# A change to a kernel

A Trainium2 kernel in raw Bass. Each change is traced through the code before it is run; then its result is given, and at the end why.

## The inputs

From the reference program:

~~~python
kernel_name = 'mk_cond_seq_d4_seqx_r4_28f910'
~~~

The reference program's inputs, by name, type and shape:

~~~text
x: float32 [64, 64, 512]
itok_B_1_2: int32 [64]
itok_B_17_1546: int32 [64]
_lenS: int32 [64]
L0_cond_W_down: float32 [3, 512, 256]
L0_cond_b_down: float32 [3, 256]
L0_cond_W_up: float32 [3, 256, 512]
L0_cond_b_up: float32 [3, 512]
L0_cond_gamma: float32 [3, 512]
L0_cond_beta: float32 [3, 512]
L1_cond_Wq: float32 [512, 512]
L1_cond_Wk: float32 [512, 512]
L1_cond_Wv: float32 [512, 512]
L1_cond_Wp: float32 [512, 512]
L1_cond_bp: float32 [512]
L1_cond_cW1: float32 [512, 2048]
L1_cond_cb1: float32 [2048]
L1_cond_cW2: float32 [2048, 512]
L1_cond_cb2: float32 [512]
L1_cond_mW1: float32 [1024, 2048]
L1_cond_mb1: float32 [2048]
L1_cond_mW2: float32 [2048, 512]
L1_cond_mb2: float32 [512]
L2_cond_W_down: float32 [3, 512, 256]
L2_cond_b_down: float32 [3, 256]
L2_cond_W_up: float32 [3, 256, 512]
L2_cond_b_up: float32 [3, 512]
L2_cond_gamma: float32 [3, 512]
L2_cond_beta: float32 [3, 512]
L3_cond_W_down: float32 [3, 512, 256]
L3_cond_b_down: float32 [3, 256]
L3_cond_W_up: float32 [3, 256, 512]
L3_cond_b_up: float32 [3, 512]
L3_cond_ln_w: float32 [3, 512]
L3_cond_ln_b: float32 [3, 512]
~~~

## The kernel

This version passes the check below. Parts that the changes do not touch are left out, as marked.

~~~python
from contextlib import ExitStack
import concourse.bass as bass
from concourse import mybir
F32 = mybir.dt.float32
F32R = mybir.dt.float32r
I32 = mybir.dt.int32
ALU = mybir.AluOpType
ACT = mybir.ActivationFunctionType
AX = mybir.AxisListType.X
P = 128
NSEQ = 64
LEN = 64
D = 512
KD = D // P
BN = 256
KB = BN // P
ROLES = 3
HID = 4 * D
CH = HID // D
GS = 8
NG = NSEQ // GS + ROLES - 1
SLOTS = NG * GS
GT = GS * LEN // P
SROWS = LEN // GT
NROWS = NSEQ * SROWS
SB = 4
SBT = NSEQ * LEN // SB
TT = SBT // P
NH = SBT // 512
HT = TT // NH
XP = 4
XT = TT // XP
SEQ_SB = NSEQ // SB
LN_EPS = 1e-5
SCALE = float(D) ** -0.5
WROW = KD * BN + KB * D + KB
def product(pe, out, terms):
    last = None
    for i, ((lh, ll), (rh, rl)) in enumerate(terms):
        pe.matmul(out, lh, rh, start=(i == 0), stop=False)
        pe.matmul(out, lh, rl, start=False, stop=False)
        last = pe.matmul(out, ll, rh, start=False, stop=(i == len(terms) - 1))
    return last
def route(nc, consts, roles, codes, cb2):
    tab_src, tab_dst, tab_row, target_bias, ident = consts
    with ExitStack() as ctx:
        def sb(name, shape, dt=F32):
            return ctx.enter_context(nc.sbuf_tensor(name, shape, dt))
        def sem(name):
            return ctx.enter_context(nc.semaphore(name))
# ... lines 51 to 55 left out
        before = sb("before", [NSEQ, NSEQ])
# ... lines 57 to 78 left out
        ps_rank = ctx.enter_context(nc.psum_tensor("ps_rank", [NSEQ, 512], F32))
        ps_slot = ctx.enter_context(nc.psum_tensor("ps_slot", [P, 512], F32))
# ... lines 81 to 87 left out
        def _(sp):
            sp.dma_start(role_i[:], roles).then_inc(small_in, 16)
            sp.dma_start(codes_i[:], codes.broadcast_to([P, NSEQ])).then_inc(small_in, 16)
            sp.dma_start(cb2_sb[:], cb2).then_inc(small_in, 16)
# ... lines 92 to 158 left out
        def _(pe):
            pe.wait_ge(made, 11)
            pe.wait_ge(dve, 3)
            pe.matmul(ps_rank[:, 0:ROLES], before[:], onehot[:], start=True, stop=True)
            pe.matmul(ps_rank[:, ROLES:2 * ROLES], ones[:], onehot[:], start=True, stop=True)\
                .then_inc(ranks, 1)
            pe.wait_ge(dve, 19)
            for n in range(NG):
                last = pe.matmul(ps_slot[:, n:n + 1], at_row[:, n * GS:(n + 1) * GS, :].rearrange("b s r -> b (s r)"),
                                 ones[:, 0:1], start=True, stop=True)
            last.then_inc(slots, 1)
def ffn_layers(nc, tag, consts, layers, src, mid, dst, w_packed, rows_packed, w_raw, fold=None):
    tab_src, tab_dst, tab_row, _, ident = consts
    NL = len(layers)
    NJ = NG * NL
    NX = NG if NL > 1 else 6
    NB = ROLES * NL
    HALF = GT // 2
    with ExitStack() as ctx:
        spare = nc.sbuf_base - 4 * (5 * KD * D + 8)
        place = [(nc.sbuf_base + 127) // 128 * 128]
        def sb(name, shape, dt=F32, at=None):
            size = 1
            for n in shape[1:]:
                size *= n
            if at is None:
                unit = 512 if 4 * size >= 512 else 32
                at = (place[0] + unit - 1) // unit * unit
                place[0] = at + 4 * size
            return nc.alloc_sbuf_tensor_at(f"{tag}_{name}", shape, dt, offset=at)
        def pair(name, shape, dt=F32):
            return [sb(f"{name}{u}", shape, dt) for u in range(2)]
        def sem(name):
            return ctx.enter_context(nc.semaphore(f"{tag}_{name}"))
        IN_SPARE = 5 if NL > 1 else 0
        x = [sb(f"x{i}", [P, GT, D], at=spare + 4 * GT * D * i if i < IN_SPARE else None) for i in range(NX)]
        xT_hi = sb("xT_hi", [P, KD, 512], F32R)
        xT_lo = sb("xT_lo", [P, KD, 512], F32R)
        wd_hi = pair("wd_hi", [P, KD, BN], F32R)
        wd_lo = pair("wd_lo", [P, KD, BN], F32R)
        wu_hi = pair("wu_hi", [P, KB, D], F32R)
        wu_lo = pair("wu_lo", [P, KB, D], F32R)
        h_hi = pair("h_hi", [P, KB, 512], F32R)
        h_lo = pair("h_lo", [P, KB, 512], F32R)
        gain = pair("gain", [P, 2, D])
        up_rows = sb("up_rows", [P, NB * D], F32R)
        raw_rows = sb("raw_rows", [P, NB * D])
        pick = sb("pick", [P, P], F32R)
        src_row = [sb(f"src_row{g}", [P, 1], I32) for g in range(NG)]
        dst_row = [sb(f"dst_row{g}", [P, 1], I32) for g in range(NG)]
        bias_down = pair("bias_down", [P, KB])
        stats = sb("stats", [P, GT, 6])
        mean_var = sb("mean_var", [P, GT, 2])
        var_eps = pair("var_eps", [P, GT])
        neg_mean = pair("neg_mean", [P, GT])
        power = sb("power", [P, GT])
        rstd = pair("rstd", [P, GT])
        shift = pair("shift", [P, GT])
        turned = [ctx.enter_context(nc.psum_tensor(f"{tag}_turned{i}", [P, HALF, KD * P], F32)) for i in range(2)]
        bank_D = [ctx.enter_context(nc.psum_tensor(f"{tag}_down{i}", [P, 512], F32)) for i in range(KB)]
        bank_U = [ctx.enter_context(nc.psum_tensor(f"{tag}_up{i}", [P, 512], F32)) for i in range(2)]
        x_in = [sem(f"x_in{u}") for u in range(2)]
        stored = [sem(f"stored{u}") for u in range(2)]
        w_in = [sem(f"w_in{u}") for u in range(2)]
        gain_in = [sem(f"gain_in{u}") for u in range(2)]
        rows_in = sem("rows_in")
        pick_made = sem("pick_made")
        rows_zeroed = sem("rows_zeroed")
        rows_hi = sem("rows_hi")
        rows_lo = sem("rows_lo")
        row_ready = sem("row_ready")
        out_row_ready = sem("out_row_ready")
        const_ready = sem("const_ready")
        tr_done = sem("tr_done")
        xhi_done = sem("xhi_done")
        xlo_done = sem("xlo_done")
        wdhi_done = sem("wdhi_done")
        wdlo_done = sem("wdlo_done")
        wuhi_done = sem("wuhi_done")
        wulo_done = sem("wulo_done")
        down_done = sem("down_done")
        gelu_done = sem("gelu_done")
        hhi_done = sem("hhi_done")
# ... lines 242 to 246 left out
        moments_done = sem("moments_done")
        rstd_done = sem("rstd_done")
        norm_done = sem("norm_done")
        mul_done = sem("mul_done")
        add_done = sem("add_done")
        last_mul = sem("last_mul")
        last_add = sem("last_add")
        fold_mm = sem("fold_mm")
        block = ctx.enter_context(nc.Block())
        @block.sync
        def _(sp):
            def row_of(j):
                at = layers[j // NG] * NG + j % NG
                return sp.value_load(tab_row[0:1, at:at + 1], min_val=0, max_val=3 * ROLES - 1)
            def load_weights(j):
                if j >= 2:
                    sp.wait_ge(wdhi_done, 2 * (j - 2) + 2)
                    sp.wait_ge(wdlo_done, j - 1)
                    sp.wait_ge(wulo_done, j - 1)
                sp.dma_start(w_raw[j % 2][:], w_packed[bass.ds(row_of(j), 1)].rearrange("a p n -> (a p) n"))\
                  .then_inc(w_in[j % 2], 16)
            def load_gain(j):
                if j >= 2:
                    sp.wait_ge(add_done, 2 * (j - 2) + 2)
                sp.dma_start(gain[j % 2][:].rearrange("p a n -> p (a n)"),
                             rows_packed[bass.ds(row_of(j), 1), 1:3, :].rearrange("r a n -> r (a n)").broadcast_to([P, 2 * D]))\
                  .then_inc(gain_in[j % 2], 16)
            load_weights(0)
            sp.wait_ge(rows_zeroed, 1)
            for p in (0, 32):
                sp.dma_start(raw_rows[p:p + 1, :].rearrange("p (r n) -> p r n", r=NB),
                             rows_packed[layers[0] * ROLES:layers[0] * ROLES + NB, 0:1, :].rearrange("r a n -> a r n"))\
                  .then_inc(rows_in, 16)
            load_weights(1)
            ahead = (1, 2, 3, NJ - 2, NJ - 1)
            for j in range(NJ):
                if j + 2 < NJ:
                    load_weights(j + 2)
                load_gain(j)
                if fold and j in ahead:
                    to, of, loaded = fold[0][ahead.index(j)]
                    sp.dma_start(to, of).then_inc(loaded, 16)
        @block.tensor
        def _(pe):
            def transposes(j):
                if j < NG:
                    pe.wait_ge(x_in[j % 2], 16 * (j // 2 + 1))
                else:
                    pe.wait_ge(add_done, 2 * (j - NG) + 2)
                if j:
                    pe.wait_ge(xlo_done, 2 * j)
                for t in range(GT):
                    for k in range(KD):
                        last = pe.transpose(turned[t // HALF][:, t % HALF, k * P:(k + 1) * P],
                                            x[j % NX][:, t, k * P:(k + 1) * P], ident[:])
                    if t % HALF == HALF - 1:
                        last.then_inc(tr_done, 1)
            def down(j):
                u = j % 2
                pe.wait_ge(xlo_done, 2 * j + 2)
                pe.wait_ge(wdlo_done, j + 1)
                for m in range(KB):
                    if j:
                        pe.wait_ge(hlo_done, KB * (j - 1) + m + 1)
                    ms = slice(m * P, (m + 1) * P)
                    product(pe, bank_D[m][:], [((wd_hi[u][:, k, ms], wd_lo[u][:, k, ms]),
                                                (xT_hi[:, k, :], xT_lo[:, k, :])) for k in range(KD)])\
                        .then_inc(down_done, 1)
            def up(j):
                u = j % 2
                at = layers[j // NG] * NG + j % NG
                row = pe.value_load(tab_row[0:1, at:at + 1], min_val=layers[0] * ROLES, max_val=layers[0] * ROLES + NB - 1)
                own = up_rows[:, bass.ds(row * D - layers[0] * ROLES * D, D)]
                pe.wait_ge(hlo_done, KB * j + KB)
                pe.wait_ge(wulo_done, j + 1)
                if j == 0:
                    pe.wait_ge(rows_lo, 1)
                    pe.wait_ge(pick_made, 2)
                for t in range(GT):
                    if j or t >= 2:
                        pe.wait_ge(y_done, GT * j + t - 1)
                    ts = slice(t * P, (t + 1) * P)
                    pe.matmul(bank_U[t % 2][:], pick[:], own, start=True, stop=False)
                    for k in range(KB):
                        pe.matmul(bank_U[t % 2][:], h_hi[u][:, k, ts], wu_hi[u][:, k, :], start=False, stop=False)
                        pe.matmul(bank_U[t % 2][:], h_hi[u][:, k, ts], wu_lo[u][:, k, :], start=False, stop=False)
                        last = pe.matmul(bank_U[t % 2][:], h_lo[u][:, k, ts], wu_hi[u][:, k, :],
                                         start=False, stop=(k == KB - 1))
                    last.then_inc(up_done, 1)
            def fold_tiles(f, tiles):
                _, pairs, fold_in, raw_in = fold
                left, right = pairs[f]
                pe.wait_ge(fold_in[f], 32)
                for m in tiles:
                    if f:
                        pe.wait_ge(raw_in[0], 16 // KD * (m + 1))
                    for k in range(KD):
                        last = pe.matmul(turned[m // HALF][:, m % HALF, :], left[:, k * D + m * P:k * D + (m + 1) * P],
                                         right[:, k * D:(k + 1) * D], start=(k == 0), stop=(k == KD - 1))
                    last.then_inc(fold_mm, 1)
            transposes(0)
            for j in range(NJ):
                down(j)
                if j + 1 < NJ:
                    transposes(j + 1)
                elif fold:
                    fold_tiles(0, range(KD // 2))
                if j:
                    up(j - 1)
                if fold and j == NJ - 1:
                    fold_tiles(0, range(KD // 2, KD))
            up(NJ - 1)
            if fold:
                fold_tiles(1, range(KD))
        @block.scalar
        def _(act):
            def split_down(j):
                u = j % 2
                act.wait_ge(w_in[u], 16 * (j // 2 + 1))
                if j >= 2:
                    act.wait_ge(down_done, KB * (j - 2) + KB)
                act.activation(wd_hi[u][:].rearrange("p k n -> p (k n)"), w_raw[u][:, 0:KD * BN], ACT.Copy).then_inc(wdhi_done, 1)
                act.activation(bias_down[u][:], w_raw[u][:, KD * BN + KB * D:WROW], ACT.Copy).then_inc(wdhi_done, 1)
            def split_up(j):
                u = j % 2
                if j >= 2:
                    act.wait_ge(up_done, GT * (j - 2) + GT)
                act.activation(wu_hi[u][:].rearrange("p k n -> p (k n)"),
                               w_raw[u][:, KD * BN:KD * BN + KB * D], ACT.Copy).then_inc(wuhi_done, 1)
            def transposed_hi(j):
                for i in range(2):
                    act.wait_ge(tr_done, 2 * j + i + 1)
                    cs = slice(i * HALF * P, (i + 1) * HALF * P)
                    act.activation(xT_hi[:, :, cs].rearrange("p k (i t) -> p i k t", i=HALF),
                                   turned[i][:].rearrange("p i (k t) -> p i k t", k=KD), ACT.Copy).then_inc(xhi_done, 1)
            def gelu(j):
                act.wait_ge(wdhi_done, 2 * j + 2)
                for m in range(KB):
                    act.wait_ge(down_done, KB * j + m + 1)
                    act.activation(bank_D[m][:], bank_D[m][:], ACT.Gelu, bias=bias_down[j % 2][:, m:m + 1]).then_inc(gelu_done, 1)
                    act.wait_ge(gelu_done, KB * j + m + 1)
                    act.activation(h_hi[j % 2][:, m, :], bank_D[m][:], ACT.Copy).then_inc(hhi_done, 1)
            def norm(j):
                act.wait_ge(rstd_done, 2 * j + 2)
                for t in range(GT):
                    act.activation(x[j % NX][:, t, :], x[j % NX][:, t, :], ACT.Identity,
                                   scale=rstd[j % 2][:, t:t + 1], bias=shift[j % 2][:, t:t + 1]).then_inc(norm_done, 1)
            def folded(f):
                for m in range(KD):
                    act.wait_ge(fold_mm, KD * f + m + 1)
                    act.activation(w_raw[f][:, m * D:(m + 1) * D], turned[m // HALF][:, m % HALF, :], ACT.Copy)\
                       .then_inc(fold[3][f], 16 // KD)
            split_down(0)
            act.wait_ge(rows_in, 32)
            act.wait_ge(rows_zeroed, 2)
            act.activation(up_rows[0:64, :], raw_rows[0:64, :], ACT.Copy).then_inc(rows_hi, 1)
            transposed_hi(0)
            for j in range(NJ):
                split_up(j)
                gelu(j)
                if j + 1 < NJ:
                    split_down(j + 1)
                    transposed_hi(j + 1)
                if j >= 2:
                    norm(j - 2)
            norm(NJ - 2)
            if fold:
                act.wait_ge(wdlo_done, NJ)
                act.wait_ge(wulo_done, NJ)
                folded(0)
            norm(NJ - 1)
            if fold:
                folded(1)
        @block.vector
        def _(v):
            def split_down(j):
                u = j % 2
                v.wait_ge(wdhi_done, 2 * j + 1)
                v.tensor_tensor(wd_lo[u][:].rearrange("p k n -> p (k n)"), w_raw[u][:, 0:KD * BN],
                                wd_hi[u][:].bitcast(F32).rearrange("p k n -> p (k n)"), ALU.subtract).then_inc(wdlo_done, 1)
            def split_up(j):
                u = j % 2
                v.wait_ge(wuhi_done, j + 1)
                v.tensor_tensor(wu_lo[u][:].rearrange("p k n -> p (k n)"), w_raw[u][:, KD * BN:KD * BN + KB * D],
                                wu_hi[u][:].bitcast(F32).rearrange("p k n -> p (k n)"), ALU.subtract).then_inc(wulo_done, 1)
            def transposed_lo(j, i):
                v.wait_ge(xhi_done, 2 * j + i + 1)
                cs = slice(i * HALF * P, (i + 1) * HALF * P)
                v.tensor_tensor(xT_lo[:, :, cs].rearrange("p k (i t) -> p i k t", i=HALF),
                                turned[i][:].rearrange("p i (k t) -> p i k t", k=KD),
                                xT_hi[:, :, cs].bitcast(F32).rearrange("p k (i t) -> p i k t", i=HALF),
                                ALU.subtract).then_inc(xlo_done, 1)
            def hidden_lo(j, m):
                v.wait_ge(hhi_done, KB * j + m + 1)
                v.tensor_tensor(h_lo[j % 2][:, m, :], bank_D[m][:], h_hi[j % 2][:, m, :].bitcast(F32),
                                ALU.subtract).then_inc(hlo_done, 1)
            def residual(j, t):
                v.wait_ge(up_done, GT * j + t + 1)
                v.tensor_tensor(x[j % NX][:, t, :], bank_U[t % 2][:], x[j % NX][:, t, :], ALU.add).then_inc(y_done, 1)
            def statistics(j, t):
                v.wait_ge(y_done, GT * j + t + 1)
                v.bn_stats(stats[:, t, :], x[j % NX][:, t, :]).then_inc(bn_done, 1)
            def aggregate(j):
                u = j % 2
                for t in range(GT):
                    v.wait_ge(bn_done, GT * j + t + 1)
                    v.bn_aggr(mean_var[:, t, :], stats[:, t, :]).then_inc(aggr_done, 1)
                if j >= 2:
                    v.wait_ge(rstd_done, 2 * (j - 2) + 2)
                v.wait_ge(aggr_done, GT * j + GT)
                v.tensor_scalar(var_eps[u][:], mean_var[:, :, 1], LN_EPS, None, ALU.add).then_inc(moments_done, 1)
                v.tensor_scalar(neg_mean[u][:], mean_var[:, :, 0], -1.0, None, ALU.mult).then_inc(moments_done, 1)
            split_down(0)
            v.wait_ge(rows_hi, 1)
            v.tensor_tensor(up_rows[32:33, :], raw_rows[32:33, :], up_rows[32:33, :].bitcast(F32), ALU.subtract)\
             .then_inc(rows_lo, 1)
            for i in range(2):
                transposed_lo(0, i)
            for j in range(NJ):
                split_up(j)
                hidden_lo(j, 0)
                if j + 1 < NJ:
                    split_down(j + 1)
                hidden_lo(j, 1)
                if j + 1 < NJ:
                    transposed_lo(j + 1, 0)
                if j:
                    residual(j - 1, 0)
                if j + 1 < NJ:
                    transposed_lo(j + 1, 1)
                if j:
                    residual(j - 1, 1)
                    statistics(j - 1, 0)
                    residual(j - 1, 2)
                    statistics(j - 1, 1)
                    residual(j - 1, 3)
                    statistics(j - 1, 2)
                    statistics(j - 1, 3)
                    aggregate(j - 1)
            j = NJ - 1
            for t in range(GT):
                residual(j, t)
                statistics(j, t)
            aggregate(j)
            v.wait_ge(gain_in[j % 2], 16 * (j // 2 + 1))
            for t in range(GT):
                v.wait_ge(norm_done, GT * j + t + 1)
                v.tensor_tensor(x[j % NX][:, t, :], x[j % NX][:, t, :], gain[j % 2][:, 0, :], ALU.mult).then_inc(last_mul, 1)
                if t:
                    v.wait_ge(last_mul, t)
                    v.tensor_tensor(x[j % NX][:, t - 1, :], x[j % NX][:, t - 1, :], gain[j % 2][:, 1, :], ALU.add).then_inc(last_add, 1)
            v.wait_ge(last_mul, GT)
            v.tensor_tensor(x[j % NX][:, GT - 1, :], x[j % NX][:, GT - 1, :], gain[j % 2][:, 1, :], ALU.add).then_inc(last_add, 1)
        @block.gpsimd
        def _(pool):
            def rstd_shift(j):
                u = j % 2
                pool.wait_ge(moments_done, 2 * j + 2)
                pool.tensor_tensor(rstd[u][:], var_eps[u][:], power[:], ALU.pow).then_inc(rstd_done, 1)
                pool.wait_ge(rstd_done, 2 * j + 1)
                pool.tensor_tensor(shift[u][:], neg_mean[u][:], rstd[u][:], ALU.mult).then_inc(rstd_done, 1)
            def gain_shift(j):
                u = j % 2
                pool.wait_ge(gain_in[u], 16 * (j // 2 + 1))
                for i in range(2):
                    ts = slice(i * HALF, (i + 1) * HALF)
                    pool.wait_ge(norm_done, GT * j + (i + 1) * HALF)
                    pool.tensor_tensor(x[j % NX][:, ts, :], x[j % NX][:, ts, :],
                                       gain[u][:, 0:1, :].broadcast_to([P, HALF, D]), ALU.mult).then_inc(mul_done, 1)
                for i in range(2):
                    ts = slice(i * HALF, (i + 1) * HALF)
                    pool.wait_ge(mul_done, 2 * j + i + 1)
                    pool.tensor_tensor(x[j % NX][:, ts, :], x[j % NX][:, ts, :],
                                       gain[u][:, 1:2, :].broadcast_to([P, HALF, D]), ALU.add).then_inc(add_done, 1)
            def gather(j):
                pool.tensor_copy(src_row[j][:], tab_src[:, j:j + 1]).then_inc(row_ready, 1)
                if j >= 2:
                    pool.wait_ge(tr_done, 2 * (j - 2) + 2)
                if j >= NX:
                    pool.wait_ge(stored[j % 2], 16 * ((j - NX) // 2 + 1))
                pool.wait_ge(row_ready, j + 1)
                pool.indirect_dma_start(out=x[j % NX][:].rearrange("p t n -> p (t n)"), out_offset=None, in_=src,
                                        in_offset=bass.IndirectOffsetOnAxis(ap=src_row[j][:], axis=0))\
                    .then_inc(x_in[j % 2], 16)
            def scatter(j):
                g = j % NG
                pool.tensor_copy(dst_row[g][:], tab_dst[:, NG + g:NG + g + 1]).then_inc(out_row_ready, 1)
                if j == NJ - 1:
                    pool.wait_ge(last_add, GT)
                else:
                    pool.wait_ge(add_done, 2 * j + 2)
                pool.wait_ge(out_row_ready, g + 1)
                pool.indirect_dma_start(out=dst, out_offset=bass.IndirectOffsetOnAxis(ap=dst_row[g][:], axis=0),
                                        in_=x[j % NX][:].rearrange("p t n -> p (t n)"), in_offset=None)\
                    .then_inc(stored[g % 2], 16)
            pool.memset(raw_rows[:], 0.0).then_inc(rows_zeroed, 1)
            pool.memset(up_rows[:].bitcast(F32), 0.0).then_inc(rows_zeroed, 1)
            pool.wait_ge(rows_zeroed, 2)
            gather(0)
            gather(1)
            pool.memset(power[:], -0.5).then_inc(const_ready, 1)
            pool.memset(pick[:].bitcast(F32), 0.0).then_inc(const_ready, 1)
            pool.wait_ge(const_ready, 2)
            for i, p in enumerate((0, 32)):
                pool.memset(pick[p:p + 1, :].bitcast(F32), 1.0).then_inc(pick_made, 1)
                pool.wait_ge(pick_made, i + 1)
            for j in range(NJ):
                if j + 2 < NG:
                    gather(j + 2)
                if j >= 2:
                    rstd_shift(j - 2)
                    gain_shift(j - 2)
                    if j - 2 >= NJ - NG:
                        scatter(j - 2)
            rstd_shift(NJ - 2)
            gain_shift(NJ - 2)
            scatter(NJ - 2)
            rstd_shift(NJ - 1)
            scatter(NJ - 1)
            for u in range(2):
                pool.wait_ge(stored[u], 16 * (NG // 2))
def core_layer(nc, consts, early, units_a, units_b, units_c, fold_m, fold_v, bias_cols, src, dst):
    _, _, _, target_bias, ident = consts
    w_rows, first_c, places, raw_in = early
    w_raw = [w[:, 0:KD * D] for w in w_rows]
    NA, NBU, NC = 2 * CH + 1, 2 * CH + 1, CH
    TILES = KD * NH
    HTILES = 2 * CH * TILES
    with ExitStack() as ctx:
        place = [nc.sbuf_base]
        def sb(name, shape, dt=F32, at=None):
            size = 1
            for x in shape[1:]:
                size *= x
            if at is None:
                unit = 512 if 4 * size >= 2048 else 32
                at = (place[0] + unit - 1) // unit * unit
                place[0] = at + 4 * size
                where[name] = at
            return nc.alloc_sbuf_tensor_at(name, shape, dt, offset=at)
        where = {}
        def sem(name):
            return ctx.enter_context(nc.semaphore(name))
# ... lines 590 to 597 left out
        h_hi = sb("h_hi", [P, KD, SBT], F32R)
        h_lo = sb("h_lo", [P, KD, SBT], F32R)
# ... lines 600 to 612 left out
        bias = sb("bias_cols", [P, 2 * HID // P + 2 * KD])
        cb1, mb1 = bias[:, 0:HID // P], bias[:, HID // P:2 * HID // P]
        bp, mb2 = bias[:, 2 * HID // P:2 * HID // P + KD], bias[:, 2 * HID // P + KD:]
        bank = [ctx.enter_context(nc.psum_tensor(f"bank{i}", [P, 512], F32)) for i in range(8)]
        x_in = [sem(f"x_in{i}") for i in range(XP)]
        bias_in = sem("bias_in")
# ... lines 619 to 621 left out
        tr_done = sem("tr_done")
        xraw_done = sem("xraw_done")
        xhi_done = sem("xhi_done")
        xlo_done = sem("xlo_done")
# ... lines 626 to 645 left out
        gelu_done = sem("gelu_done")
        hhi_done = sem("hhi_done")
# ... lines 648 to 656 left out
        met = sem("met")
        def settled(eng):
            eng.sem_inc(met, 1)
        def cols(n):
            return slice(n * 512, (n + 1) * 512)
# ... lines 662 to 949 left out
                def hidden_lo(c):
                    for q in range(TILES):
                        n, j = q % NH, q // NH
                        v.wait_ge(hhi_done, HTILES * s + TILES * c + q + 1)
                        v.tensor_tensor(h_lo[:, j, cols(n)], g[q % 2][:], h_hi[:, j, cols(n)].bitcast(F32),
                                        ALU.subtract).then_inc(hlo_done, 1)
# ... lines 956 to 996 left out
        def _(pool):
            pool.memset(probs[:], 0.0).then_inc(zeroed, 1)
            with pool.Fori(0, SB) as s:
                pool.wait_ge(av_mm, TT * s + TT)
                for m in range(KD):
                    pool.tensor_copy(cms[:, m, :].rearrange("p (b l) -> p b l", l=LEN),
                                     target_bias[:, m, bass.ds(s * SEQ_SB, SEQ_SB)]
                                     .rearrange("p (b a) -> p b a", a=1).broadcast_to([P, SEQ_SB, LEN]))\
                        .then_inc(init_done, 1)
# ... lines 1006 to 1013 left out
def build(nc, x, roles, codes, cb2, wqT, wkT, wvT, wp, w_packed, rows_packed,
          units_a, units_b, units_c, bias_cols, out):
    def scratch(name, shape):
        return nc.dram_tensor(name, shape, F32, kind="Internal").ap()
# ... lines 1018 to 1022 left out
    with ExitStack() as ctx:
        def sb(name, shape, dt=F32):
            return ctx.enter_context(nc.sbuf_tensor(name, shape, dt))
        consts = (sb("tab_src", [P, 2 * NG], I32), sb("tab_dst", [P, 2 * NG], I32), sb("tab_row", [1, 3 * NG], I32),
                  sb("target_bias", [P, KD, NSEQ]), sb("ident", [P, P]))
        route(nc, consts, roles, codes, cb2)
        w_raw = [sb(f"w_raw{i}", [P, WROW]) for i in range(2)]
# ... lines 1030 to 1034 left out
        raw_in = [ctx.enter_context(nc.semaphore(f"raw_in{i}")) for i in range(2)]
        fold_in = [ctx.enter_context(nc.semaphore(f"fold_in{i}")) for i in range(2)]
# ... lines 1037 to 1044 left out
def kernel(x, itok_B_1_2, itok_B_17_1546, _lenS,
# ... lines 1046 to 1053 left out
    def both(*arrays):
        return np.concatenate([np.asarray(a) for a in arrays])
# ... lines 1056 to 1061 left out
    w_packed = np.concatenate([packed_linear(w_down), packed_linear(w_up),
                               np.stack([column_tiles(b) for b in b_down])], axis=-1)
# ... lines 1064 to 1082 left out
    for name, a in host.items():
        arrays[f"in_{name}"] = np.ascontiguousarray(a)
        args[name] = nc.dram_tensor(f"in_{name}", a.shape, mybir.dt.from_np(a.dtype), kind="ExternalInput").ap()
    out = nc.dram_tensor("out_rows", (NROWS + NG * P, GT * D), F32, kind="ExternalOutput").ap()
# ... lines 1087 to 1090 left out
~~~

## The check

Each version is built for the chip and then run in the instruction-level simulator with its race detector on. The run must end, and the outputs must be finite and agree with the reference within bounds. A version can fail by a data race, a semaphore race, a deadlock, NaN or inf, wrong values, a read of memory that it has not written, or a refusal by the build. The simulator fills memory that was never written with NaN and refuses most reads of bytes that still belong to an earlier tile.

## Change 1, to the kernel above

~~~diff
--- before.py
+++ after.py
@@ -174,6 +174,7 @@
     NX = NG if NL > 1 else 6
     NB = ROLES * NL
     HALF = GT // 2
+    DOWN = KD * BN
     with ExitStack() as ctx:
         spare = nc.sbuf_base - 4 * (5 * KD * D + 8)
         place = [(nc.sbuf_base + 127) // 128 * 128]
@@ -185,7 +186,9 @@
                 unit = 512 if 4 * size >= 512 else 32
                 at = (place[0] + unit - 1) // unit * unit
                 place[0] = at + 4 * size
+            where[name] = at
             return nc.alloc_sbuf_tensor_at(f"{tag}_{name}", shape, dt, offset=at)
+        where = {}
         def pair(name, shape, dt=F32):
             return [sb(f"{name}{u}", shape, dt) for u in range(2)]
         def sem(name):
@@ -194,26 +197,27 @@
         x = [sb(f"x{i}", [P, GT, D], at=spare + 4 * GT * D * i if i < IN_SPARE else None) for i in range(NX)]
         xT_hi = sb("xT_hi", [P, KD, 512], F32R)
         xT_lo = sb("xT_lo", [P, KD, 512], F32R)
+        raw_rows = sb("raw_rows", [P, NB * D], at=where["xT_hi"])
         wd_hi = pair("wd_hi", [P, KD, BN], F32R)
         wd_lo = pair("wd_lo", [P, KD, BN], F32R)
-        wu_hi = pair("wu_hi", [P, KB, D], F32R)
-        wu_lo = pair("wu_lo", [P, KB, D], F32R)
+        wu_hi = sb("wu_hi", [P, NB, KB, D], F32R)
+        wu_lo = sb("wu_lo", [P, NB, KB, D], F32R)
         h_hi = pair("h_hi", [P, KB, 512], F32R)
         h_lo = pair("h_lo", [P, KB, 512], F32R)
-        gain = pair("gain", [P, 2, D])
+        if NL > 1:
+            gain = [w[:, DOWN:DOWN + 2 * D].rearrange("p (a n) -> p a n", a=2) for w in w_raw]
+        else:
+            gain = [g[:] for g in pair("gain", [P, 2, D])]
         up_rows = sb("up_rows", [P, NB * D], F32R)
-        raw_rows = sb("raw_rows", [P, NB * D])
         pick = sb("pick", [P, P], F32R)
         src_row = [sb(f"src_row{g}", [P, 1], I32) for g in range(NG)]
         dst_row = [sb(f"dst_row{g}", [P, 1], I32) for g in range(NG)]
-        bias_down = pair("bias_down", [P, KB])
+        bias_down = sb("bias_down", [P, NB, KB])
         stats = sb("stats", [P, GT, 6])
         mean_var = sb("mean_var", [P, GT, 2])
-        var_eps = pair("var_eps", [P, GT])
-        neg_mean = pair("neg_mean", [P, GT])
-        power = sb("power", [P, GT])
-        rstd = pair("rstd", [P, GT])
-        shift = pair("shift", [P, GT])
+        columns = sb("columns", [P, 9, GT])
+        var_eps, neg_mean, rstd, shift = ([columns[:, 2 * i + u, :] for u in range(2)] for i in range(4))
+        power = columns[:, 8, :]
         turned = [ctx.enter_context(nc.psum_tensor(f"{tag}_turned{i}", [P, HALF, KD * P], F32)) for i in range(2)]
         bank_D = [ctx.enter_context(nc.psum_tensor(f"{tag}_down{i}", [P, 512], F32)) for i in range(KB)]
         bank_U = [ctx.enter_context(nc.psum_tensor(f"{tag}_up{i}", [P, 512], F32)) for i in range(2)]
@@ -221,6 +225,8 @@
         stored = [sem(f"stored{u}") for u in range(2)]
         w_in = [sem(f"w_in{u}") for u in range(2)]
         gain_in = [sem(f"gain_in{u}") for u in range(2)]
+        wu_in = sem("wu_in")
+        bias_in = sem("bias_in")
         rows_in = sem("rows_in")
         pick_made = sem("pick_made")
         rows_zeroed = sem("rows_zeroed")
@@ -252,40 +258,53 @@
         last_mul = sem("last_mul")
         last_add = sem("last_add")
         fold_mm = sem("fold_mm")
+        def row_of(eng, j):
+            at = layers[j // NG] * NG + j % NG
+            return eng.value_load(tab_row[0:1, at:at + 1], min_val=0, max_val=3 * ROLES - 1)
+        def own_row(eng, j):
+            at = layers[j // NG] * NG + j % NG
+            low = ROLES * (layers[j // NG])
+            return eng.value_load(tab_row[0:1, at:at + 1], min_val=low, max_val=low + ROLES - 1) - layers[0] * ROLES
         block = ctx.enter_context(nc.Block())
         @block.sync
         def _(sp):
-            def row_of(j):
-                at = layers[j // NG] * NG + j % NG
-                return sp.value_load(tab_row[0:1, at:at + 1], min_val=0, max_val=3 * ROLES - 1)
-            def load_weights(j):
+            def load_down(j):
                 if j >= 2:
-                    sp.wait_ge(wdhi_done, 2 * (j - 2) + 2)
+                    sp.wait_ge(wdhi_done, j - 1)
                     sp.wait_ge(wdlo_done, j - 1)
-                    sp.wait_ge(wulo_done, j - 1)
-                sp.dma_start(w_raw[j % 2][:], w_packed[bass.ds(row_of(j), 1)].rearrange("a p n -> (a p) n"))\
+                sp.dma_start(w_raw[j % 2][:, 0:DOWN],
+                             w_packed[bass.ds(row_of(sp, j), 1), :, 0:DOWN].rearrange("a p n -> (a p) n"))\
                   .then_inc(w_in[j % 2], 16)
+            def load_up(r):
+                sp.dma_start(wu_lo[:, r].bitcast(F32).rearrange("p k n -> p (k n)"),
+                             w_packed[layers[0] * ROLES + r, :, DOWN:DOWN + KB * D]).then_inc(wu_in, 16)
             def load_gain(j):
                 if j >= 2:
                     sp.wait_ge(add_done, 2 * (j - 2) + 2)
-                sp.dma_start(gain[j % 2][:].rearrange("p a n -> p (a n)"),
-                             rows_packed[bass.ds(row_of(j), 1), 1:3, :].rearrange("r a n -> r (a n)").broadcast_to([P, 2 * D]))\
+                sp.dma_start(gain[j % 2].rearrange("p a n -> p (a n)"),
+                             rows_packed[bass.ds(row_of(sp, j), 1), 1:3, :].rearrange("r a n -> r (a n)").broadcast_to([P, 2 * D]))\
                   .then_inc(gain_in[j % 2], 16)
-            load_weights(0)
+            load_down(0)
+            sp.dma_start(bias_down[:], w_packed[layers[0] * ROLES:layers[0] * ROLES + NB, :, DOWN + KB * D:WROW]
+                         .rearrange("r p n -> p r n")).then_inc(bias_in, 16)
             sp.wait_ge(rows_zeroed, 1)
             for p in (0, 32):
                 sp.dma_start(raw_rows[p:p + 1, :].rearrange("p (r n) -> p r n", r=NB),
                              rows_packed[layers[0] * ROLES:layers[0] * ROLES + NB, 0:1, :].rearrange("r a n -> a r n"))\
                   .then_inc(rows_in, 16)
-            load_weights(1)
+            for r in range(ROLES):
+                load_up(r)
+            load_down(1)
             ahead = (1, 2, 3, NJ - 2, NJ - 1)
             for j in range(NJ):
                 if j + 2 < NJ:
-                    load_weights(j + 2)
+                    load_down(j + 2)
                 load_gain(j)
                 if fold and j in ahead:
                     to, of, loaded = fold[0][ahead.index(j)]
                     sp.dma_start(to, of).then_inc(loaded, 16)
+                if NL > 1 and j < ROLES:
+                    load_up(ROLES + j)
         @block.tensor
         def _(pe):
             def transposes(j):
@@ -312,26 +331,27 @@
                     product(pe, bank_D[m][:], [((wd_hi[u][:, k, ms], wd_lo[u][:, k, ms]),
                                                 (xT_hi[:, k, :], xT_lo[:, k, :])) for k in range(KD)])\
                         .then_inc(down_done, 1)
-            def up(j):
+            def up(j, tiles, row):
                 u = j % 2
-                at = layers[j // NG] * NG + j % NG
-                row = pe.value_load(tab_row[0:1, at:at + 1], min_val=layers[0] * ROLES, max_val=layers[0] * ROLES + NB - 1)
-                own = up_rows[:, bass.ds(row * D - layers[0] * ROLES * D, D)]
+                own = up_rows[:, bass.ds(row * D, D)]
+                hi = [wu_hi[:, bass.ds(row, 1), k, :].rearrange("p a n -> p (a n)") for k in range(KB)]
+                lo = [wu_lo[:, bass.ds(row, 1), k, :].rearrange("p a n -> p (a n)") for k in range(KB)]
                 pe.wait_ge(hlo_done, KB * j + KB)
-                pe.wait_ge(wulo_done, j + 1)
                 if j == 0:
+                    pe.wait_ge(wulo_done, ROLES)
                     pe.wait_ge(rows_lo, 1)
                     pe.wait_ge(pick_made, 2)
-                for t in range(GT):
+                if NL > 1 and j == NG:
+                    pe.wait_ge(wulo_done, NB)
+                for t in tiles:
                     if j or t >= 2:
                         pe.wait_ge(y_done, GT * j + t - 1)
                     ts = slice(t * P, (t + 1) * P)
                     pe.matmul(bank_U[t % 2][:], pick[:], own, start=True, stop=False)
                     for k in range(KB):
-                        pe.matmul(bank_U[t % 2][:], h_hi[u][:, k, ts], wu_hi[u][:, k, :], start=False, stop=False)
-                        pe.matmul(bank_U[t % 2][:], h_hi[u][:, k, ts], wu_lo[u][:, k, :], start=False, stop=False)
-                        last = pe.matmul(bank_U[t % 2][:], h_lo[u][:, k, ts], wu_hi[u][:, k, :],
-                                         start=False, stop=(k == KB - 1))
+                        pe.matmul(bank_U[t % 2][:], h_hi[u][:, k, ts], hi[k], start=False, stop=False)
+                        pe.matmul(bank_U[t % 2][:], h_hi[u][:, k, ts], lo[k], start=False, stop=False)
+                        last = pe.matmul(bank_U[t % 2][:], h_lo[u][:, k, ts], hi[k], start=False, stop=(k == KB - 1))
                     last.then_inc(up_done, 1)
             def fold_tiles(f, tiles):
                 _, pairs, fold_in, raw_in = fold
@@ -347,16 +367,19 @@
             transposes(0)
             for j in range(NJ):
                 down(j)
+                if j:
+                    row = own_row(pe, j - 1)
+                    up(j - 1, range(1), row)
                 if j + 1 < NJ:
                     transposes(j + 1)
                 elif fold:
+                    pe.wait_ge(xlo_done, 2 * NJ)
                     fold_tiles(0, range(KD // 2))
                 if j:
-                    up(j - 1)
-                if fold and j == NJ - 1:
-                    fold_tiles(0, range(KD // 2, KD))
-            up(NJ - 1)
+                    up(j - 1, range(1, GT), row)
+            up(NJ - 1, range(GT), own_row(pe, NJ - 1))
             if fold:
+                fold_tiles(0, range(KD // 2, KD))
                 fold_tiles(1, range(KD))
         @block.scalar
         def _(act):
@@ -365,30 +388,29 @@
                 act.wait_ge(w_in[u], 16 * (j // 2 + 1))
                 if j >= 2:
                     act.wait_ge(down_done, KB * (j - 2) + KB)
-                act.activation(wd_hi[u][:].rearrange("p k n -> p (k n)"), w_raw[u][:, 0:KD * BN], ACT.Copy).then_inc(wdhi_done, 1)
-                act.activation(bias_down[u][:], w_raw[u][:, KD * BN + KB * D:WROW], ACT.Copy).then_inc(wdhi_done, 1)
-            def split_up(j):
-                u = j % 2
-                if j >= 2:
+                act.activation(wd_hi[u][:].rearrange("p k n -> p (k n)"), w_raw[u][:, 0:DOWN], ACT.Copy).then_inc(wdhi_done, 1)
+            def split_up(r):
+                act.wait_ge(wu_in, 16 * ROLES * (r // ROLES + 1))
+                act.activation(wu_hi[:, r].rearrange("p k n -> p (k n)"),
+                               wu_lo[:, r].bitcast(F32).rearrange("p k n -> p (k n)"), ACT.Copy).then_inc(wuhi_done, 1)
+            def transposed_hi(j, i):
+                act.wait_ge(tr_done, 2 * j + i + 1)
+                if j:
+                    act.wait_ge(down_done, KB * (j - 1) + KB)
+                cs = slice(i * HALF * P, (i + 1) * HALF * P)
+                act.activation(xT_hi[:, :, cs].rearrange("p k (i t) -> p i k t", i=HALF),
+                               turned[i][:].rearrange("p i (k t) -> p i k t", k=KD), ACT.Copy).then_inc(xhi_done, 1)
+            def gelu(j, m, row):
+                act.wait_ge(down_done, KB * j + m + 1)
+                act.activation(bank_D[m][:], bank_D[m][:], ACT.Gelu,
+                               bias=bias_down[:, bass.ds(row, 1), m:m + 1].rearrange("p a b -> p (a b)")).then_inc(gelu_done, 1)
+                if j >= 2 and m == 0:
                     act.wait_ge(up_done, GT * (j - 2) + GT)
-                act.activation(wu_hi[u][:].rearrange("p k n -> p (k n)"),
-                               w_raw[u][:, KD * BN:KD * BN + KB * D], ACT.Copy).then_inc(wuhi_done, 1)
-            def transposed_hi(j):
-                for i in range(2):
-                    act.wait_ge(tr_done, 2 * j + i + 1)
-                    cs = slice(i * HALF * P, (i + 1) * HALF * P)
-                    act.activation(xT_hi[:, :, cs].rearrange("p k (i t) -> p i k t", i=HALF),
-                                   turned[i][:].rearrange("p i (k t) -> p i k t", k=KD), ACT.Copy).then_inc(xhi_done, 1)
-            def gelu(j):
-                act.wait_ge(wdhi_done, 2 * j + 2)
-                for m in range(KB):
-                    act.wait_ge(down_done, KB * j + m + 1)
-                    act.activation(bank_D[m][:], bank_D[m][:], ACT.Gelu, bias=bias_down[j % 2][:, m:m + 1]).then_inc(gelu_done, 1)
-                    act.wait_ge(gelu_done, KB * j + m + 1)
-                    act.activation(h_hi[j % 2][:, m, :], bank_D[m][:], ACT.Copy).then_inc(hhi_done, 1)
-            def norm(j):
+                act.wait_ge(gelu_done, KB * j + m + 1)
+                act.activation(h_hi[j % 2][:, m, :], bank_D[m][:], ACT.Copy).then_inc(hhi_done, 1)
+            def norm(j, tiles):
                 act.wait_ge(rstd_done, 2 * j + 2)
-                for t in range(GT):
+                for t in tiles:
                     act.activation(x[j % NX][:, t, :], x[j % NX][:, t, :], ACT.Identity,
                                    scale=rstd[j % 2][:, t:t + 1], bias=shift[j % 2][:, t:t + 1]).then_inc(norm_done, 1)
             def folded(f):
@@ -400,35 +422,46 @@
             act.wait_ge(rows_in, 32)
             act.wait_ge(rows_zeroed, 2)
             act.activation(up_rows[0:64, :], raw_rows[0:64, :], ACT.Copy).then_inc(rows_hi, 1)
-            transposed_hi(0)
+            for r in range(ROLES):
+                split_up(r)
+            split_down(1)
+            act.wait_ge(rows_lo, 1)
+            act.wait_ge(bias_in, 16)
+            for i in range(2):
+                transposed_hi(0, i)
             for j in range(NJ):
-                split_up(j)
-                gelu(j)
+                row = own_row(act, j)
+                for m in range(KB):
+                    gelu(j, m, row)
+                if j >= 2:
+                    norm(j - 2, range(HALF))
                 if j + 1 < NJ:
-                    split_down(j + 1)
-                    transposed_hi(j + 1)
+                    for i in range(2):
+                        transposed_hi(j + 1, i)
                 if j >= 2:
-                    norm(j - 2)
-            norm(NJ - 2)
+                    norm(j - 2, range(HALF, GT))
+                if j + 2 < NJ:
+                    split_down(j + 2)
+                if NL > 1 and 2 <= j < 2 + ROLES:
+                    split_up(ROLES + j - 2)
+            norm(NJ - 2, range(GT))
             if fold:
                 act.wait_ge(wdlo_done, NJ)
-                act.wait_ge(wulo_done, NJ)
                 folded(0)
-            norm(NJ - 1)
+            norm(NJ - 1, range(GT))
             if fold:
                 folded(1)
         @block.vector
         def _(v):
             def split_down(j):
                 u = j % 2
-                v.wait_ge(wdhi_done, 2 * j + 1)
-                v.tensor_tensor(wd_lo[u][:].rearrange("p k n -> p (k n)"), w_raw[u][:, 0:KD * BN],
+                v.wait_ge(wdhi_done, j + 1)
+                v.tensor_tensor(wd_lo[u][:].rearrange("p k n -> p (k n)"), w_raw[u][:, 0:DOWN],
                                 wd_hi[u][:].bitcast(F32).rearrange("p k n -> p (k n)"), ALU.subtract).then_inc(wdlo_done, 1)
-            def split_up(j):
-                u = j % 2
-                v.wait_ge(wuhi_done, j + 1)
-                v.tensor_tensor(wu_lo[u][:].rearrange("p k n -> p (k n)"), w_raw[u][:, KD * BN:KD * BN + KB * D],
-                                wu_hi[u][:].bitcast(F32).rearrange("p k n -> p (k n)"), ALU.subtract).then_inc(wulo_done, 1)
+            def split_up(r):
+                v.wait_ge(wuhi_done, r + 1)
+                v.tensor_tensor(wu_lo[:, r].rearrange("p k n -> p (k n)"), wu_lo[:, r].bitcast(F32).rearrange("p k n -> p (k n)"),
+                                wu_hi[:, r].bitcast(F32).rearrange("p k n -> p (k n)"), ALU.subtract).then_inc(wulo_done, 1)
             def transposed_lo(j, i):
                 v.wait_ge(xhi_done, 2 * j + i + 1)
                 cs = slice(i * HALF * P, (i + 1) * HALF * P)
@@ -454,28 +487,38 @@
                 if j >= 2:
                     v.wait_ge(rstd_done, 2 * (j - 2) + 2)
                 v.wait_ge(aggr_done, GT * j + GT)
-                v.tensor_scalar(var_eps[u][:], mean_var[:, :, 1], LN_EPS, None, ALU.add).then_inc(moments_done, 1)
-                v.tensor_scalar(neg_mean[u][:], mean_var[:, :, 0], -1.0, None, ALU.mult).then_inc(moments_done, 1)
+                v.tensor_scalar(var_eps[u], mean_var[:, :, 1], LN_EPS, None, ALU.add).then_inc(moments_done, 1)
+                v.tensor_scalar(neg_mean[u], mean_var[:, :, 0], -1.0, None, ALU.mult).then_inc(moments_done, 1)
+            def gain_shift(j, tiles, before):
+                v.wait_ge(gain_in[j % 2], 16 * (j // 2 + 1))
+                for i, t in enumerate(tiles):
+                    v.wait_ge(norm_done, GT * j + t + 1)
+                    v.tensor_tensor(x[j % NX][:, t, :], x[j % NX][:, t, :], gain[j % 2][:, 0, :], ALU.mult).then_inc(last_mul, 1)
+                for i, t in enumerate(tiles):
+                    v.wait_ge(last_mul, before + i + 1)
+                    v.tensor_tensor(x[j % NX][:, t, :], x[j % NX][:, t, :], gain[j % 2][:, 1, :], ALU.add).then_inc(last_add, 1)
             split_down(0)
             v.wait_ge(rows_hi, 1)
             v.tensor_tensor(up_rows[32:33, :], raw_rows[32:33, :], up_rows[32:33, :].bitcast(F32), ALU.subtract)\
              .then_inc(rows_lo, 1)
+            for r in range(ROLES):
+                split_up(r)
             for i in range(2):
                 transposed_lo(0, i)
             for j in range(NJ):
-                split_up(j)
-                hidden_lo(j, 0)
                 if j + 1 < NJ:
                     split_down(j + 1)
-                hidden_lo(j, 1)
+                for m in range(KB):
+                    hidden_lo(j, m)
+                if j:
+                    residual(j - 1, 0)
                 if j + 1 < NJ:
                     transposed_lo(j + 1, 0)
                 if j:
-                    residual(j - 1, 0)
+                    residual(j - 1, 1)
                 if j + 1 < NJ:
                     transposed_lo(j + 1, 1)
                 if j:
-                    residual(j - 1, 1)
                     statistics(j - 1, 0)
                     residual(j - 1, 2)
                     statistics(j - 1, 1)
@@ -483,43 +526,39 @@
                     statistics(j - 1, 2)
                     statistics(j - 1, 3)
                     aggregate(j - 1)
+                if NL > 1 and 2 <= j < 2 + ROLES:
+                    split_up(ROLES + j - 2)
             j = NJ - 1
             for t in range(GT):
                 residual(j, t)
                 statistics(j, t)
             aggregate(j)
-            v.wait_ge(gain_in[j % 2], 16 * (j // 2 + 1))
-            for t in range(GT):
-                v.wait_ge(norm_done, GT * j + t + 1)
-                v.tensor_tensor(x[j % NX][:, t, :], x[j % NX][:, t, :], gain[j % 2][:, 0, :], ALU.mult).then_inc(last_mul, 1)
-                if t:
-                    v.wait_ge(last_mul, t)
-                    v.tensor_tensor(x[j % NX][:, t - 1, :], x[j % NX][:, t - 1, :], gain[j % 2][:, 1, :], ALU.add).then_inc(last_add, 1)
-            v.wait_ge(last_mul, GT)
-            v.tensor_tensor(x[j % NX][:, GT - 1, :], x[j % NX][:, GT - 1, :], gain[j % 2][:, 1, :], ALU.add).then_inc(last_add, 1)
+            gain_shift(j - 1, range(HALF), 0)
+            gain_shift(j, range(GT), HALF)
         @block.gpsimd
         def _(pool):
             def rstd_shift(j):
                 u = j % 2
                 pool.wait_ge(moments_done, 2 * j + 2)
-                pool.tensor_tensor(rstd[u][:], var_eps[u][:], power[:], ALU.pow).then_inc(rstd_done, 1)
+                if j >= 2:
+                    pool.wait_ge(norm_done, GT * (j - 2) + GT)
+                pool.tensor_tensor(rstd[u], var_eps[u], power, ALU.pow).then_inc(rstd_done, 1)
                 pool.wait_ge(rstd_done, 2 * j + 1)
-                pool.tensor_tensor(shift[u][:], neg_mean[u][:], rstd[u][:], ALU.mult).then_inc(rstd_done, 1)
-            def gain_shift(j):
+                pool.tensor_tensor(shift[u], neg_mean[u], rstd[u], ALU.mult).then_inc(rstd_done, 1)
+            def gain_shift(j, halves):
                 u = j % 2
                 pool.wait_ge(gain_in[u], 16 * (j // 2 + 1))
-                for i in range(2):
+                for i in halves:
                     ts = slice(i * HALF, (i + 1) * HALF)
                     pool.wait_ge(norm_done, GT * j + (i + 1) * HALF)
                     pool.tensor_tensor(x[j % NX][:, ts, :], x[j % NX][:, ts, :],
                                        gain[u][:, 0:1, :].broadcast_to([P, HALF, D]), ALU.mult).then_inc(mul_done, 1)
-                for i in range(2):
+                for n, i in enumerate(halves):
                     ts = slice(i * HALF, (i + 1) * HALF)
-                    pool.wait_ge(mul_done, 2 * j + i + 1)
+                    pool.wait_ge(mul_done, 2 * j + n + 1)
                     pool.tensor_tensor(x[j % NX][:, ts, :], x[j % NX][:, ts, :],
                                        gain[u][:, 1:2, :].broadcast_to([P, HALF, D]), ALU.add).then_inc(add_done, 1)
             def gather(j):
-                pool.tensor_copy(src_row[j][:], tab_src[:, j:j + 1]).then_inc(row_ready, 1)
                 if j >= 2:
                     pool.wait_ge(tr_done, 2 * (j - 2) + 2)
                 if j >= NX:
@@ -530,9 +569,11 @@
                     .then_inc(x_in[j % 2], 16)
             def scatter(j):
                 g = j % NG
-                pool.tensor_copy(dst_row[g][:], tab_dst[:, NG + g:NG + g + 1]).then_inc(out_row_ready, 1)
                 if j == NJ - 1:
-                    pool.wait_ge(last_add, GT)
+                    pool.wait_ge(last_add, HALF + GT)
+                elif j == NJ - 2:
+                    pool.wait_ge(last_add, HALF)
+                    pool.wait_ge(add_done, 2 * j + 1)
                 else:
                     pool.wait_ge(add_done, 2 * j + 2)
                 pool.wait_ge(out_row_ready, g + 1)
@@ -540,28 +581,35 @@
                                         in_=x[j % NX][:].rearrange("p t n -> p (t n)"), in_offset=None)\
                     .then_inc(stored[g % 2], 16)
             pool.memset(raw_rows[:], 0.0).then_inc(rows_zeroed, 1)
+            for j in range(2):
+                pool.tensor_copy(src_row[j][:], tab_src[:, j:j + 1]).then_inc(row_ready, 1)
+                gather(j)
             pool.memset(up_rows[:].bitcast(F32), 0.0).then_inc(rows_zeroed, 1)
-            pool.wait_ge(rows_zeroed, 2)
-            gather(0)
-            gather(1)
-            pool.memset(power[:], -0.5).then_inc(const_ready, 1)
+            pool.memset(power, -0.5).then_inc(const_ready, 1)
             pool.memset(pick[:].bitcast(F32), 0.0).then_inc(const_ready, 1)
             pool.wait_ge(const_ready, 2)
             for i, p in enumerate((0, 32)):
                 pool.memset(pick[p:p + 1, :].bitcast(F32), 1.0).then_inc(pick_made, 1)
                 pool.wait_ge(pick_made, i + 1)
+            for j in range(2, NG):
+                pool.tensor_copy(src_row[j][:], tab_src[:, j:j + 1]).then_inc(row_ready, 1)
+            for g in range(NG):
+                pool.tensor_copy(dst_row[g][:], tab_dst[:, NG + g:NG + g + 1]).then_inc(out_row_ready, 1)
             for j in range(NJ):
                 if j + 2 < NG:
                     gather(j + 2)
                 if j >= 2:
                     rstd_shift(j - 2)
-                    gain_shift(j - 2)
-                    if j - 2 >= NJ - NG:
-                        scatter(j - 2)
+                if j >= 3:
+                    gain_shift(j - 3, range(2))
+                    if j - 3 >= NJ - NG:
+                        scatter(j - 3)
+            gain_shift(NJ - 3, range(2))
+            scatter(NJ - 3)
             rstd_shift(NJ - 2)
-            gain_shift(NJ - 2)
+            rstd_shift(NJ - 1)
+            gain_shift(NJ - 2, range(1, 2))
             scatter(NJ - 2)
-            rstd_shift(NJ - 1)
             scatter(NJ - 1)
             for u in range(2):
                 pool.wait_ge(stored[u], 16 * (NG // 2))
~~~

### Trace

1. The diff, in order.
- `DOWN = 1024`, the `where` map, and `raw_rows` placed at the address of `xT_hi`.
- `wu_hi`/`wu_lo` become resident `[P, NB, KB, D]`. `gain` sits inside `w_raw` when `NL > 1`. `bias_down` holds all rows, and `columns` packs nine small tiles.
- New semaphores `wu_in` and `bias_in`, and helpers `row_of` and `own_row`.
- SP: `load_down`, a one-time bias load, and `load_up(r)` for 0..2 before the loop and 3..5 in trips 0..2.
- PE: `up` split into tile 0 and the rest, dynamic row slices, fold moved and given an `xlo_done` wait.
- ACT: `split_up` per row, `transposed_hi` per half, `gelu` per m, `norm` in halves.
- DVE: `split_up` in place, new `gain_shift`, reordered residuals.
- Pool: index copies hoisted, gain work one trip later, and half of job NJ-2 given to DVE.

2. Space, `NL = 2`, in bytes. In the placed region: x5..x9 40960, xT 16384, wd 16384, wu 2*24576 = 49152, h 16384, up_rows 12288, pick 512, small tiles 320+320+64+96+32+160 = 992. That is 153056. The visible base holds about 1856 of constants, two `w_raw` at 8224, and the 40992 that `spare` steps back over: 59296, rounded to 59392. The end is 212448, against the Trainium skill's roughly 208 KiB usable (212992). It fits narrowly on the printed allocations; some base lines are left out, so this closes only that far. With `NL = 1`, wu halves and the sum is smaller.

3. Does `raw_rows` over `xT_hi` clash? It is 12288 bytes at `NL = 2`, covering `xT_hi` and half of `xT_lo`. ACT's read ends before `rows_hi`, and DVE's read ends at `rows_lo`. ACT then executes `act.wait_ge(rows_lo, 1)` before `transposed_hi(0, i)`, and `xT_lo` is written after `xhi_done`. The SP row loads wait on `rows_zeroed` 1, the first memset. Closed.

4. Does `gain` inside `w_raw` clash? It is columns 1024..2047 of 2050, while `load_down` writes 0..1023. `folded` writes 0..2047, but `IN_SPARE` puts x over the spare area when `NL > 1`, which points to the fold running at `NL = 1`, where gain has its own tiles. Closed on that reading.

5. Are the reused down buffers ordered? `load_down(j)` waits `wdhi_done` and `wdlo_done` at j-1, one increment per job each, so j = 2 waits 1. `split_down(j)` waits `down_done` 2(j-2)+2 before replacing `wd_hi`. `transposed_hi(j, i)` gains `down_done` 2(j-1)+2, which protects `xT_hi` from the running down product. `gelu(j, 0)` waits `up_done` 4(j-2)+4 before writing `h_hi`. Closed.

6. Does the later Pool schedule deadlock or miscount? At trip 4 (`NL = 1`), `gather(6)` waits `stored[0]` 16, and `scatter(0)` was issued in trip 3; `scatter(2)` follows in trip 5. At trip 6, `gather(8)` waits 32, from scatters 0 and 2. SP trip j waits `add_done` for j-2, which Pool issues in trip j+1 after `rstd_shift(j-1)`. That needs PE `up(j-1)`, hence weights up to j+1, issued in SP trip j-1. No cycle appears. For NJ-2, one multiply brings `mul_done` to 2j+1, matching the wait with n = 0, and the scatter waits `add_done` 2j+1 and `last_add` 2. The last scatter waits 6. Closed.

7. Are the dynamic operands legal? `own_row` gives 0..2 for the first layer of a call and 3..5 for the second, inside `NB`. PE already took a register slice of `up_rows`; the new `wu` slices have the same form. The bias slice for ACT collapses to `[P, 1]`, and `bias_in` 16 is awaited before the first gelu. `wu_lo` is rewritten by DVE from its own bytes element for element. Closed.

8. Does `wu_in` identify its loads? Every load has `.then_inc(wu_in, 16)`. ACT waits `16 * ROLES * (r // ROLES + 1)`: 48 for rows 0..2, 96 for rows 3..5. The 48 wait is sound only if no fourth load can increment before it is met.

9. SP order at `NL = 2`: `load_down(0)`, bias, row loads, `load_up(0)`, `load_up(1)`, `load_up(2)`, `load_down(1)`, then trip 0: `load_down(2)`, `load_gain(0)`, `load_up(3)`. `load_down(2)` waits only `wdhi_done` 1 and `wdlo_done` 1. `load_gain(0)` waits nothing.

10. Who gives those two increments? ACT's first act is `split_down(0)`, giving `wdhi_done` 1; it depends on `w_in[0]` alone. DVE's first act is `split_down(0)`, giving `wdlo_done` 1. ACT then still has `rows_in` 32, `rows_zeroed` 2 and the `up_rows` copy before `split_up(0)` waits `wu_in` 48. So SP can issue `load_up(3)` while ACT has not passed that wait and while loads 0..2 are still landing.

11. Does queue order save it? The Trainium skill's DMA page says completion is not FIFO per issuing engine, and that two in-flight DMAs sharing a semaphore can let a wait pass before the earlier one has landed. For example, 16+16+12 from rows 0..2 plus 4 from row 3 makes 48 while row 2 is incomplete. ACT would then read stale `wu_lo[:, 2]`. Nothing printed orders it.

12. Do trips 1 and 2 share this? `load_down(3)` waits `wdhi_done` 2, ACT's `split_down(1)`, which is placed after `split_up(0..2)`. Loads 4 and 5 therefore come after the 48 wait. Only `load_up(3)` is loose, and only in the two-layer call; at `NL = 1` it is not issued.

13. Weighing. Space is tight but sums inside the limit, and the job pipeline closes. The certain structural fault is the 48 wait on `wu_in`, which increments from the fourth load can help meet. The unordered read of `wu_lo` is its consequence. The forecast is a semaphore race report in the two-layer call.

Verdict before the run: it fails with a semaphore race (chance of passing: 9 in 100).

### Result

The version failed with a semaphore race.

~~~text
SemaphoreRace: Activation (I-8014) waits for semaphore $207 last_wu_in >= 48, which can be met by SP (I-5096) (incremented it to 16), SP (I-5097) (incremented it to 32), SP (I-5098) (incremented it to 48) and also by SP (I-5097) (incremented it to 32), SP (I-5098) (incremented it to 48), SP (I-5145) (incremented it to 64): on hardware the wait may pass after either.
~~~

## Trying a fix

Steps 8 to 12 found this: I-5145 is `load_up(3)`, whose increment to 64 can replace part of I-5096 in Activation's `last_wu_in >= 48`. A repair must order it after that wait; `wuhi_done` at `ROLES` on SP follows all three 48 waits.

~~~diff
--- before.py
+++ after.py
@@ -305,4 +305,5 @@
                     sp.dma_start(to, of).then_inc(loaded, 16)
                 if NL > 1 and j < ROLES:
+                    sp.wait_ge(wuhi_done, ROLES)
                     load_up(ROLES + j)
         @block.tensor
~~~

`wuhi_done` 3 is given after ACT has passed every 48 wait, so rows 3 to 5 can no longer count toward it; the 96 wait counts all six loads. The new SP wait needs only loads, row copies and memsets already issued, so no cycle arises. Space is unchanged. The remaining risk is a second fault hidden by this one, in the narrow space total, the fold or the later Pool schedule, though their counts close. Chance of passing: 82 in 100.

The patched version passed the check.

The run confirms that the report is gone and shows no second fault; it was not run on a chip. This is a cure, slightly stronger than needed: "must order it after that wait" is too strict, since an SP wait for `wu_in` 48 would also do. The memset of `up_rows` is Pool's, not necessarily "already issued". Row 3's load no longer overlaps the first three `split_up` copies.

## Why change 1 failed

A count of 48 proves rows 0 to 2 landed only if no other load can add to it before they have landed. The rule is that an uncounted increment is safe when ordered after the wait or after the counted increments. The increment of `load_up(3)` was ordered after neither. The Trainium skill's DMA page says why: completion is not FIFO per issuing engine.

Before the change, `load_weights(j + 2)` waited for `wdhi_done` 2j+2, which ACT gives after passing its `w_in` wait for job j, so a later load on the same semaphore could not help meet that wait.

A chip can be harmed: that page measured stale reads on trn2 when in-flight DMAs shared a semaphore. Here ACT could copy stale `wu_lo`.

The trace in hindsight. Steps 8 to 12 decided it and hold. The example in step 11, 16+16+12+4 = 48, uses partial increments where the message uses whole loads; both leave a row incomplete. By step 12's order, `load_down(3)` already waits for `wdhi_done` 2, given after `split_up(2)`, so the added wait holds back only `load_up(3)`.

The sums of step 2 recount to 153056 and 212448, but with base lines left out. Step 4 rests on a guess about which call folds, and step 7 on the unprinted values of `layers`. The patched version passed with those lines unchanged, so the build and the simulator accept the space, the overlays and the Pool order.

To carry over. When a change puts several DMA loads on one semaphore with a wait for only the first group, check whether the issuing queue can start the next group's load before the first group is known to have landed, by that wait or by another.
